# Coupled oscillator RK4 scan with a quantized gated feed-forward and normalized residual

A Trainium2 kernel in raw Bass, and a series of changes to it. Each change is traced through the code, then its result is given.

A setup block unpacks the FP4 feed-forward weights and splits them and the coupling matrix into high and low F16 parts. The main block runs 16 blocks of 16 RK4 steps, four stages a step: ACT takes tanh of the state, PE forms the coupling products in PSUM, and DVE writes the local terms to PSUM slots of their own and reduces these and the products to the next state. Between scan stages the engines work through a fixed schedule that runs the feed-forward, norm and residual of earlier blocks from `hist`. Order between the engines of the main block comes from semaphores in two sets, `even` and `odd`, used by alternate blocks. Pool clears the set of the previous block with `sem_clear` once its waits are past, and reports that through `other_cleared`, on which DVE waits in step 12.

## The inputs

The reference program's inputs, by name, type and shape:

~~~text
x: float32 [8, 256, 512]
cond_2048: float32 [8, 512]
L0_cond_coupling: float32 [512, 512]
L0_cond_bias: float32 [512]
L0_ffn_gate_up_packed: int32 [2816, 64]
L0_ffn_gate_up_scales: float16 [4, 2816]
L0_ffn_down_packed: int32 [512, 176]
L0_ffn_down_scales: float16 [11, 512]
~~~

## The kernel

This version passes the check below.

~~~python
from contextlib import ExitStack
import numpy as np
import concourse.bass as bass
from concourse import mybir
F32 = mybir.dt.float32
F16 = mybir.dt.float16
I32 = mybir.dt.int32
ALU = mybir.AluOpType
ACT = mybir.ActivationFunctionType
AX = mybir.AxisListType
B, T, N = 8, 256, 512
I = 1408
P = 128
KT = N // P
HC = KT // 2
HB = HC * B
STEPS = 16
BLOCKS = T // STEPS
STAGES = 4 * STEPS
HS = STEPS // 2
TOK = STEPS * B
UNITS = I // P
UW = 2 * KT * P + N
COPIES = 2
DT, EPSILON, ALPHA, BETA, CLAMP = 0.01, 0.08, 0.7, 0.8, 20.0
S = 65536.0
CH = DT / 2
AH = CH * EPSILON
COEF = [CH, 2 * CH, CH / 3]
STAGE_COEF = [0, 0, 1, 2]
def linear_parts():
    r, p, q1, q2, q3, q4, one = np.eye(7)
    a, b = AH, BETA
    p2 = p + a * (q1 + ALPHA * one - b * p)
    p3 = p + a * (q2 + ALPHA * one - b * p2)
    p4 = p + 2 * a * (q3 + ALPHA * one - b * p3)
    p_next = (-p + p2 + 2 * p3 + p4 + a * (q4 + ALPHA * one - b * p4)) / 3
    return np.stack([q1 + CH * (r - p), q1 + CH * (r - p2), q1 + 2 * CH * (r - p3),
                     (-q1 + q2 + 2 * q3 + q4 + CH * (r - p4)) / 3, p_next])
BY_R, BY_P, BY_Q1, BY_Q2, BY_Q3, BY_Q4, BY_ONE = range(7)
P_SHIFT = ALPHA / BETA
def shifted_parts():
    linear = linear_parts()
    linear[:, BY_ONE] += linear[:, BY_P] * P_SHIFT
    linear[-1, BY_ONE] -= P_SHIFT
    assert abs(linear[-1, BY_ONE]) < 1e-12 and linear[-1, BY_R] == 0
    return linear
LINEAR = shifted_parts()
ROWS = len(LINEAR) - 1
SUM_R_PARTS = ROWS * KT
BY_OWN = [float(x) for x in LINEAR[-1]]
P_UNIT = BY_OWN[BY_Q4]
P_ROW = [float(LINEAR[i, BY_P] * P_UNIT) for i in range(ROWS)]
P_SUM = [1.0, BY_OWN[BY_P] / (BY_OWN[BY_Q3] / P_UNIT), 1.0, BY_OWN[BY_Q3] / P_UNIT]
assert abs(P_SUM[1] * P_SUM[3] * P_UNIT / BY_OWN[BY_Q1] - 1) < 2.0 ** -23
assert abs(P_SUM[3] * P_UNIT / BY_OWN[BY_Q2] - 1) < 2.0 ** -23
CUBE = [-COEF[STAGE_COEF[i]] / (3 * S * S) for i in range(4)]
SHIFT = [(COEF[STAGE_COEF[i]] + LINEAR[i, BY_Q1 + i]) / CUBE[i] for i in range(4)]
W_SCALE = 64.0
H_SCALE = 2.0 ** -9
Y_SCALE = W_SCALE * H_SCALE
UNPACK_BUFS = 3
FP4_BITS = 2.0 ** 14
EPS = 1e-6
LOCALS = STEPS * 27
FFN_FIRST = 2
GU_PARTS = 4
DOWN_PARTS = 4
DOWN_LAG = 5
START_LATE = 4
CATCH_UP = 6
def ffn_schedule(late, catch_up):
    gate_ups = [(u, j) for u in range(UNITS) for j in range(2 * GU_PARTS * KT)]
    downs = [(u, j) for u in range(UNITS) for j in range(2 * DOWN_PARTS)]
    down_cost = N // 2 // P
    even = (len(gate_ups) + down_cost * (len(downs) - 2 * DOWN_PARTS)) / STAGES
    at, done, budget, s = {}, {}, 0.0, FFN_FIRST
    while gate_ups or downs:
        if s >= FFN_FIRST + late + catch_up:
            budget += even
        elif s >= FFN_FIRST + late:
            budget += even * (late + catch_up) / catch_up
        while gate_ups or downs:
            down_now = downs and s >= done.get(downs[0][0], s) + DOWN_LAG
            if not (down_now or gate_ups) or budget < (down_cost if down_now else 1):
                break
            u, j = (downs if down_now else gate_ups).pop(0)
            at.setdefault(s, []).append(("down" if down_now else "gate_up", u, j))
            budget -= down_cost if down_now else 1
            if not down_now and j == 2 * GU_PARTS * KT - 1:
                done[u] = s
        s += 1
    return at, done
class Schedule:
    def __init__(self, late, catch_up):
        self.pe, gate_up = ffn_schedule(late, catch_up)
        self.silu = {s + 1: u for u, s in gate_up.items()}
        self.h32 = {s + 2: u for u, s in gate_up.items()}
        self.hh = {s + 3: u for u, s in gate_up.items()}
        self.hl = {s + 4: u for u, s in gate_up.items()}
        self.norm_sum = max(self.pe) + 1
        self.norm_root = self.norm_sum + 1
        busy = set(self.h32) | set(self.hl) | {s + STAGES for s in (*self.h32, *self.hl)}
        free = [s for s in range(self.norm_sum + 3, 2 * STAGES) if s not in busy]
        self.norm_out = {s: n for n, s in enumerate(free[:KT])}
        self.end = max(self.norm_out) + 1
    def rest(self):
        return [{s: x for s, x in part.items() if s >= STAGES} for part in
                (self.pe, self.silu, self.h32, self.hh, self.hl)] + [self.norm_sum]
SCHEDULE = Schedule(0, 0)
FIRST_SCHEDULE = Schedule(START_LATE, CATCH_UP)
assert FIRST_SCHEDULE.rest() == SCHEDULE.rest()
assert UNITS % 2 == 1
class Signals:
    def __init__(self, new, tag, parity):
        self.parity = parity
        made = []
        def sem(name):
            made.append(new(f"{name}_{tag}"))
            return made[-1]
        self.q_ready = sem("q_ready")
        self.tanh_hi = sem("tanh_hi")
        self.tanh_32 = sem("tanh_32")
        self.tanh_lo = sem("tanh_lo")
        self.products = sem("products")
        self.local = sem("local")
        self.clipped = sem("clipped")
        self.other_cleared = sem("other_cleared")
        self.sum_r_ready = sem("sum_r_ready")
        self.drive_lo = sem("drive_lo")
        self.drive_hi = sem("drive_hi")
        self.xh_ready = sem("xh_ready")
        self.xl_ready = sem("xl_ready")
        self.gu_ready = sem("gu_ready")
        self.silu_ready = sem("silu_ready")
        self.h32_ready = sem("h32_ready")
        self.hh_ready = sem("hh_ready")
        self.hl_ready = sem("hl_ready")
        self.down_done = sem("down_done")
        self.sumsq_ready = sem("sumsq_ready")
        self.rinv_ready = sem("rinv_ready")
        self.out_ready = sem("out_ready")
        self.xres_in = sem("xres_in")
        self.osb_free = sem("osb_free")
        self.range = range(made[0].num, made[-1].num + 1)
        assert len(self.range) == len(made)
def program(nc, x, drive, cond_t, coupling_t, bias_t, packed, scales, out):
    ctx = ExitStack()
    def sb(name, shape, dt=F32):
        return ctx.enter_context(nc.sbuf_tensor(name, shape, dt))
    def sem(name):
        return ctx.enter_context(nc.semaphore(name))
    with ctx:
        coup = sb("coup", [P, KT, N])
        wscan = sb("wscan", [P, 3, 2, KT, N], F16)
        hist = sb("hist", [P, KT, STEPS, B])
        q_raw = sb("q_raw", [P, KT, B])
        q_stage = [sb(f"q_stage{i}", [P, KT, B]) for i in (2, 3, 4)]
        p_state = sb("p_state", [P, KT, B])
        p_part = [sb(f"p_part{i}", [P, KT, B]) for i in range(4)]
        th = [sb(f"th{i}", [P, KT, 2, B], F16) for i in range(2)]
        t32 = sb("t32", [P, KT, B])
        q_sq = sb("q_sq", [P, KT, B])
        q_cub = sb("q_cub", [P, KT, B])
        constant = sb("constant", [P, ROWS, KT])
        sum_r = sb("sum_r", [P, STEPS, ROWS, KT, B])
        with_p = [sb(f"with_p{i}", [P, KT, B]) for i in range(ROWS)]
        with_q1 = [sb(f"with_q1_{i}", [P, KT, B]) for i in (1, 2, 3)]
        with_q2 = [sb(f"with_q2_{i}", [P, KT, B]) for i in (2, 3)]
        with_q3 = sb("with_q3", [P, KT, B])
        bias = sb("bias", [P, KT])
        dr = sb("dr", [P, STEPS, KT, B])
        wffn = sb("wffn", [P, UNITS, 2, UW], F16)
        raw = [sb(f"raw{i}", [P, UW], I32) for i in range(UNPACK_BUFS)]
        sc = [sb(f"sc{i}", [P, UW], F16) for i in range(UNPACK_BUFS)]
        nib = [sb(f"nib{i}", [P, UW], I32) for i in range(2)]
        w32 = [sb(f"w32_{i}", [P, UW]) for i in range(UNPACK_BUFS)]
        shift = sb("shift", [P, 1], I32)
        xh = [sb(f"xh{i}", [P, KT, TOK], F16) for i in range(2)]
        xl = [sb(f"xl{i}", [P, KT, TOK], F16) for i in range(2)]
        silu = [sb(f"silu{i}", [P, TOK]) for i in range(2)]
        h32 = [sb(f"h32_{i}", [P, TOK]) for i in range(2)]
        hh = [sb(f"hh{i}", [P, TOK], F16) for i in range(2)]
        hl = [sb(f"hl{i}", [P, TOK], F16) for i in range(2)]
        junk = sb("junk", [P, N])
        sumsq = sb("sumsq", [P, 1])
        meansq = sb("meansq", [P, 1])
        rinv = sb("rinv", [P, 1])
        mhalf = sb("mhalf", [P, 1])
        xres = sb("xres", [P, N])
        osb = sb("osb", [P, N])
        APART = 256
        scan_ps = ctx.enter_context(nc.psum_tensor("scan_ps", [P, 6 * APART], F32))
        gu_ps = [ctx.enter_context(nc.psum_tensor(f"gu_ps{i}", [P, 512], F32)) for i in range(2)]
        y_ps = [ctx.enter_context(nc.psum_tensor(f"y_ps{i}", [P, N], F32)) for i in range(2)]
        wide_prod, three = [], []
        for half in range(2):
            slots = scan_ps[:, half * 3 * APART:(half + 1) * 3 * APART].rearrange("p (k r) -> p k r", k=3)
            own = slots[:, :, 0:HB]
            wide_prod.append(slots[:, half:half + 2, 0:COPIES * HB].rearrange("p k (r e) -> p k r e", r=COPIES))
            three.append(own.rearrange("p k (c b) -> p c b k", b=B))
        local_ps = scan_ps[:, 2 * APART:4 * APART].rearrange("p (h r) -> p h r", h=2)[:, :, 0:HB]
        def halves(tile):
            return tile.rearrange("p (h c) b -> p h (c b)", h=2)
        scan_in = sem("scan_in")
        loaded = sem("loaded")
        coup_in = sem("coup_in")
        raw_in = [sem(f"raw_in{i}") for i in range(UNPACK_BUFS)]
        iota_done = sem("iota_done")
        setup_link = sem("setup_link")
        constants = sem("constants")
        coup_hi = sem("coup_hi")
        sums_set = sem("sums_set")
        dq_w32 = sem("dq_w32")
        dq_hi = sem("dq_hi")
        dq_lo = sem("dq_lo")
        stored = sem("stored")
        signals = [Signals(sem, "even", 0), Signals(sem, "odd", 1)]
        def wait_unit(engine, name, f, g, u):
            if u >= 2:
                engine.wait_ge(name(f), u - 1)
            elif g:
                engine.wait_ge(name(g), UNITS - 1 + u)
        def gate_up(pe, f, g, u, j):
            b = (u + f.parity) % 2
            half, r = divmod(j, GU_PARTS * KT)
            kt, which = divmod(r, GU_PARTS)
            part, tokens = ((0, xh), (0, xl), (1, xh), (1, xl))[which]
            col = (half * KT + kt) * P
            if j == 0:
                wait_unit(pe, lambda s: s.h32_ready, f, g, u)
            if u == 0 and half == 0 and which == 0:
                pe.wait_ge(f.xl_ready, kt + 1)
            i = nc.tensor.matmul(gu_ps[b][:, half * P:(half + 1) * P], wffn[:, u, part, col:col + P],
                                 tokens[f.parity][:, kt, :], start=(r == 0), stop=(r == GU_PARTS * KT - 1))
            if j == 2 * GU_PARTS * KT - 1:
                i.then_inc(f.gu_ready, 1)
        def down(pe, f, u, j):
            b = (u + f.parity) % 2
            if j == 0:
                pe.wait_ge(f.hl_ready, u + 1)
            which, half = divmod(j, 2)
            part, h = ((0, hh), (0, hl), (1, hh), (1, hl))[which]
            cols = slice(half * N // 2, (half + 1) * N // 2)
            i = nc.tensor.matmul(y_ps[f.parity][:, cols], h[b][:, :], wffn[:, u, part, 2 * KT * P:][:, cols],
                                 start=(u == 0 and j == 0), stop=(u == UNITS - 1 and which == DOWN_PARTS - 1),
                                 skip_group_check=True)
            if j == 2 * DOWN_PARTS - 1:
                i.then_inc(f.down_done, 1)
        def ffn_silu(act, f, g, u):
            b = (u + f.parity) % 2
            act.wait_ge(f.gu_ready, u + 1)
            wait_unit(act, lambda s: s.h32_ready, f, g, u)
            nc.scalar.activation(silu[b][:, :], gu_ps[b][:, 0:P], ACT.Silu,
                                 scale=1.0 / W_SCALE).then_inc(f.silu_ready, 1)
        def ffn_h32(dve, f, g, u):
            b = (u + f.parity) % 2
            dve.wait_ge(f.silu_ready, u + 1)
            wait_unit(dve, lambda s: s.hl_ready, f, g, u)
            nc.vector.scalar_tensor_tensor(h32[b][:, :], gu_ps[b][:, P:2 * P], H_SCALE / W_SCALE,
                                           silu[b][:, :], ALU.mult, ALU.mult).then_inc(f.h32_ready, 1)
        def ffn_hh(act, f, g, u):
            b = (u + f.parity) % 2
            act.wait_ge(f.h32_ready, u + 1)
            wait_unit(act, lambda s: s.down_done, f, g, u)
            nc.scalar.activation(hh[b][:, :], h32[b][:, :], ACT.Copy).then_inc(f.hh_ready, 1)
        def ffn_hl(dve, f, u):
            b = (u + f.parity) % 2
            dve.wait_ge(f.hh_ready, u + 1)
            nc.vector.tensor_tensor(hl[b][:, :], h32[b][:, :], hh[b][:, :], ALU.subtract).then_inc(f.hl_ready, 1)
        def hist_high(act, f, c):
            nc.scalar.activation(xh[f.parity][:, c, :], hist[:, c].rearrange("p t b -> p (t b)"), ACT.Copy,
                                 scale=1.0 / S).then_inc(f.xh_ready, 1)
        def hist_low(dve, f, c):
            dve.wait_ge(f.xh_ready, c + 1)
            nc.vector.scalar_tensor_tensor(xl[f.parity][:, c, :], hist[:, c].rearrange("p t b -> p (t b)"), 1.0 / S,
                                           xh[f.parity][:, c, :], ALU.mult, ALU.subtract).then_inc(f.xl_ready, 1)
        def norm_sum(act, f):
            act.wait_ge(f.down_done, UNITS)
            nc.scalar.activation(junk[:, :], y_ps[f.parity][:, :], ACT.Square,
                                 accum_out=sumsq[:, 0:1]).then_inc(f.sumsq_ready, 1)
        def norm_root(pool, f):
            pool.wait_ge(f.sumsq_ready, 1)
            nc.gpsimd.tensor_scalar(meansq[:, :], sumsq[:, :], 1.0 / N, EPS * Y_SCALE * Y_SCALE,
                                    ALU.mult, ALU.add).then_inc(f.rinv_ready, 1)
            pool.wait_ge(f.rinv_ready, 1)
            nc.gpsimd.tensor_tensor(rinv[:, :], meansq[:, :], mhalf[:, :], ALU.pow).then_inc(f.rinv_ready, 1)
        def norm_out(dve, f, n):
            if n == 0:
                dve.wait_ge(f.rinv_ready, 2)
                dve.wait_ge(f.xres_in, 16)
                dve.wait_ge(f.osb_free, 1)
            c = slice(n * P, (n + 1) * P)
            nc.vector.scalar_tensor_tensor(osb[:, c], y_ps[f.parity][:, c], rinv[:, 0:1], xres[:, c],
                                           ALU.mult, ALU.add).then_inc(f.out_ready, 1)
        def act_ffn(act, plan, f, g, s):
            if s in plan.silu:
                ffn_silu(act, f, g, plan.silu[s])
            if s in plan.hh:
                ffn_hh(act, f, g, plan.hh[s])
            if s == plan.norm_sum:
                norm_sum(act, f)
        def dve_ffn(dve, plan, f, g, s):
            if s in plan.h32:
                ffn_h32(dve, f, g, plan.h32[s])
            if s in plan.hl:
                ffn_hl(dve, f, plan.hl[s])
            if s in plan.norm_out:
                norm_out(dve, f, plan.norm_out[s])
        def pe_ffn(pe, plan, f, g, s):
            for kind, u, j in plan.pe.get(s, []):
                if kind == "gate_up":
                    gate_up(pe, f, g, u, j)
                else:
                    down(pe, f, u, j)
        def sum_drive(n, half, done):
            row, c = divmod(n, KT)
            steps = slice(half * HS, (half + 1) * HS)
            nc.scalar.activation(sum_r[:, steps, row, c, :], dr[:, steps, c, :], ACT.Identity,
                                 bias=constant[:, row, c:c + 1],
                                 scale=float(LINEAR[row, BY_R] * S)).then_inc(done, 1)
        def sp_store(sp, f, k):
            sp.wait_ge(f.out_ready, KT)
            sp.dma_start(x_rows(out, k), osb[:, :]).then_inc(stored, 16)
            sp.wait_ge(stored, 16)
            sp.sem_inc(stored, -16)
        def sp_residual(sp, f, k):
            sp.sem_inc(f.osb_free, 1)
            sp.dma_start(xres[:, :], x_rows(x, k)).then_inc(f.xres_in, 16)
        def x_rows(ap, k):
            return ap.rearrange("b (k t) n -> k t b n", t=STEPS)[k]
        with nc.Block() as block:
            @block.sync
            def _(sp):
                def load_unit(u):
                    b = u % UNPACK_BUFS
                    if u >= UNPACK_BUFS:
                        sp.wait_ge(dq_w32, u - UNPACK_BUFS + 1)
                    words = packed[u].unsqueeze(1)
                    sp.dma_start(raw[b][:, :], words.to_broadcast([P // 8, 8, UW])).then_inc(raw_in[b], 16)
                    sp.dma_start(sc[b][:, :], scales[u:u + 1, :].to_broadcast([P, UW])).then_inc(raw_in[b], 16)
                sp.dma_start(q_raw[:, :, :], cond_t).then_inc(scan_in, 16)
                sp.dma_start(bias[:, :], bias_t).then_inc(scan_in, 16)
                load_unit(0)
                for half in range(2):
                    sp.dma_start(dr[:, half * HS:(half + 1) * HS], drive[half]).then_inc(loaded, 16)
                load_unit(1)
                load_unit(2)
                sp.dma_start(coup[:, :, :], coupling_t).then_inc(coup_in, 16)
                for u in range(3, UNITS):
                    load_unit(u)
                sp.wait_ge(loaded, 32)
            @block.gpsimd
            def _(pool):
                nc.gpsimd.iota(shift[:, :], [[0, 1]], base=P - 1, channel_multiplier=-1).then_inc(iota_done, 1)
                nc.gpsimd.memset(mhalf[:, :], -0.5)
                for u in range(UNITS):
                    pool.wait_ge(dq_hi, u + 1)
                    nc.gpsimd.tensor_tensor(wffn[:, u, 1, :], w32[u % UNPACK_BUFS][:, :], wffn[:, u, 0, :],
                                            ALU.subtract).then_inc(dq_lo, 1)
            @block.scalar
            def _(act):
                nc.scalar.preload_act_table(ACT.Silu)
                act.wait_ge(loaded, 32)
                act.wait_ge(constants, ROWS)
                for n in range(SUM_R_PARTS):
                    sum_drive(n, 0, sums_set)
                for u in range(UNITS):
                    act.wait_ge(dq_w32, u + 1)
                    nc.scalar.activation(wffn[:, u, 0, :], w32[u % UNPACK_BUFS][:, :], ACT.Copy).then_inc(dq_hi, 1)
                    if u == 1:
                        act.wait_ge(coup_in, 16)
                        for n, coef in enumerate(COEF):
                            nc.scalar.activation(wscan[:, n, 0], coup[:, :, :], ACT.Copy,
                                                 scale=coef * S).then_inc(coup_hi, 1)
            @block.vector
            def _(dve):
                count = [0]
                def link(ins):
                    count[0] += 1
                    ins.then_inc(setup_link, 1)
                    dve.wait_ge(setup_link, count[0])
                dve.wait_ge(scan_in, 32)
                nc.vector.tensor_scalar(p_state[:, :, :], q_raw[:, :, :], -P_SHIFT, S / P_UNIT, ALU.add, ALU.mult)
                nc.vector.tensor_scalar(hist[:, :, STEPS - 1, :], q_raw[:, :, :], S, None, ALU.mult)
                for row in range(ROWS):
                    nc.vector.tensor_scalar(constant[:, row], bias[:, :], float(LINEAR[row, BY_R] * S),
                                            float(LINEAR[row, BY_ONE] * S), ALU.mult, ALU.add).then_inc(constants, 1)
                dve.wait_ge(constants, ROWS)
                dve.wait_ge(iota_done, 1)
                link(nc.vector.tensor_scalar(shift[:, :], shift[:, :], 7, 2, ALU.bitwise_and,
                                             ALU.logical_shift_left))
                link(nc.vector.tensor_copy(q_raw[:, :, :], hist[:, :, STEPS - 1, :]))
                def unpack(u):
                    b = u % UNPACK_BUFS
                    bits = nib[u % 2]
                    dve.wait_ge(raw_in[b], 32 * (u // UNPACK_BUFS + 1))
                    link(nc.vector.tensor_scalar(bits[:, :], raw[b][:, :], shift[:, 0:1], -(1 << 28),
                                                 ALU.logical_shift_left, ALU.bitwise_and))
                    link(nc.vector.tensor_scalar(bits[:, :], bits[:, :], 3, 0x8E000000 - (1 << 32),
                                                 ALU.arith_shift_right, ALU.bitwise_and))
                    fp4 = bits[:, :].bitcast(F16).rearrange("p (n two) -> p n two", two=2)[:, :, 1]
                    if u >= UNPACK_BUFS:
                        dve.wait_ge(dq_lo, u - UNPACK_BUFS + 1)
                    nc.vector.scalar_tensor_tensor(w32[b][:, :], fp4, FP4_BITS * W_SCALE, sc[b][:, :],
                                                   ALU.mult, ALU.mult).then_inc(dq_w32, 1)
                for u in range(UNPACK_BUFS + 1):
                    unpack(u)
                dve.wait_ge(sums_set, SUM_R_PARTS)
                for row in (0, 1):
                    nc.vector.scalar_tensor_tensor(with_p[row][:, :, :], p_state[:, :, :], P_ROW[row],
                                                   sum_r[:, 0, row], ALU.mult, ALU.add)
                for n, coef in enumerate(COEF):
                    dve.wait_ge(coup_hi, n + 1)
                    nc.vector.scalar_tensor_tensor(wscan[:, n, 1], coup[:, :, :], coef * S, wscan[:, n, 0],
                                                   ALU.mult, ALU.subtract)
                for u in range(UNPACK_BUFS + 1, UNITS):
                    unpack(u)
        def jobs(now, before, ffn, rest, s):
            here = []
            if rest and STAGES + s < SCHEDULE.end:
                here.append((SCHEDULE, before, now, STAGES + s))
            if ffn:
                here.append((SCHEDULE, now, before, s) if rest else (FIRST_SCHEDULE, now, None, s))
            return here
        def sp_block(sp, k, now, before, ffn, rest):
            if before:
                sp.wait_ge(before.sum_r_ready, 2 * SUM_R_PARTS)
            sp.dma_start(dr[:, 0:HS], drive[2 * k + 2]).then_inc(now.drive_lo, 16)
            if rest:
                sp_store(sp, before, k - 2)
            if ffn:
                sp_residual(sp, now, k - 1)
            sp.wait_ge(now.sum_r_ready, SUM_R_PARTS)
            sp.dma_start(dr[:, HS:STEPS], drive[2 * k + 3]).then_inc(now.drive_hi, 16)
        def pe_block(pe, now, before, ffn, rest):
            def couple(s, part, k_half, n_half, tanh_parts=2):
                w, t_in = STAGE_COEF[s % 4], th[s % 2]
                for c in range(HC):
                    for kt in range(k_half * HC, (k_half + 1) * HC):
                        cols = slice((n_half * HC + c) * P, (n_half * HC + c + 1) * P)
                        to = wide_prod[n_half][:, :, :, c * B:(c + 1) * B]
                        first = part == 1 and k_half == 0 and c == 0 and kt == 0
                        last = part == 0 and k_half == 1 and c == HC - 1 and kt == KT - 1
                        both = tanh_parts == 2
                        moving = t_in[:, kt, :, :].unsqueeze(2).to_broadcast([P, 2, COPIES, B])
                        i = nc.tensor.matmul(to if both else to[:, 0], wscan[:, w, part, kt, cols],
                                             moving if both else moving[:, 0],
                                             start=first, stop=last, skip_group_check=True)
                return i
            for s in range(STAGES):
                pe.wait_ge(now.tanh_hi, 2 * s + 1)
                couple(s, 1, 0, 0, 1)
                if s:
                    pe.wait_ge(now.q_ready, 2 * s)
                elif before:
                    pe.wait_ge(before.q_ready, 2 * STAGES)
                couple(s, 1, 0, 1, 1)
                pe.wait_ge(now.tanh_hi, 2 * s + 2)
                couple(s, 1, 1, 0, 1)
                pe.wait_ge(now.tanh_lo, 2 * s + 1)
                couple(s, 0, 0, 0)
                couple(s, 0, 0, 1)
                pe.wait_ge(now.tanh_lo, 2 * s + 2)
                couple(s, 0, 1, 0).then_inc(now.products, 1)
                couple(s, 1, 1, 1)
                couple(s, 0, 1, 1).then_inc(now.products, 1)
                for job in jobs(now, before, ffn, rest, s):
                    pe_ffn(pe, *job)
        def act_block(act, now, before, ffn, rest):
            for s in range(STAGES):
                q = q_raw if s % 4 == 0 else q_stage[s % 4 - 1]
                for half in range(2):
                    c = slice(half * HC, (half + 1) * HC)
                    if s:
                        act.wait_ge(now.q_ready, 2 * s - 1 + half)
                    elif before:
                        act.wait_ge(before.q_ready, 2 * STAGES - 1 + half)
                    nc.scalar.activation(th[s % 2][:, c, 0, :], q[:, c, :], ACT.Tanh,
                                         scale=1.0 / S).then_inc(now.tanh_hi, 1)
                    nc.scalar.activation(t32[:, c, :], q[:, c, :], ACT.Tanh,
                                         scale=1.0 / S).then_inc(now.tanh_32, 1)
                if ffn and s in (1, 2):
                    act.wait_ge(before.clipped, STEPS)
                    for c in range((s - 1) * HC, s * HC):
                        hist_high(act, now, c)
                if s == 1 and before:
                    act.wait_ge(before.drive_hi, 16)
                if s == 2 * SUM_R_PARTS:
                    act.wait_ge(now.drive_lo, 16)
                if s < 2 * SUM_R_PARTS and s % 2 == 1:
                    sum_drive(s // 2, 1, now.sum_r_ready)
                if s >= 2 * SUM_R_PARTS and s % 2 == 0:
                    sum_drive(s // 2 - SUM_R_PARTS, 0, now.sum_r_ready)
                for job in jobs(now, before, ffn, rest, s):
                    act_ffn(act, *job)
        def dve_block(dve, now, before, ffn, rest):
            linear = [with_p[0], with_q1[0], with_q2[0], with_q3]
            count = [0]
            def local(ins):
                count[0] += 1
                ins.then_inc(now.local, 1)
                return count[0]
            def add(to, x, factor, base):
                return local(nc.vector.scalar_tensor_tensor(to, x, factor, base, ALU.mult, ALU.add))
            def low_part(s, half):
                c = slice(half * HC, (half + 1) * HC)
                dve.wait_ge(now.tanh_32, 2 * s + 1 + half)
                nc.vector.tensor_tensor(th[s % 2][:, c, 1, :], t32[:, c, :], th[s % 2][:, c, 0, :],
                                        ALU.subtract).then_inc(now.tanh_lo, 1)
            def square(q):
                return local(nc.vector.tensor_tensor(q_sq[:, :, :], q, q, ALU.mult))
            def cube(i, q):
                return local(nc.vector.scalar_tensor_tensor(q_cub[:, :, :], q_sq[:, :, :], SHIFT[i], q,
                                                            ALU.add, ALU.mult))
            def cube_in(i):
                return local(nc.vector.scalar_tensor_tensor(local_ps, halves(q_cub[:, :, :]), CUBE[i],
                                                            halves(linear[i][:, :, :]), ALU.mult, ALU.add))
            def add_p(row, step):
                return add(with_p[row][:, :, :], p_state[:, :, :], P_ROW[row], sum_r[:, step % STEPS, row])
            def finish(s):
                i = s % 4
                q_next = q_raw if i == 3 else q_stage[i]
                for job in jobs(now, before, ffn, rest, s):
                    dve_ffn(dve, *job)
                if ffn and s in (1, 2):
                    for c in range((s - 1) * HC, s * HC):
                        hist_low(dve, now, c)
                dve.wait_ge(now.local, in_psum)
                for half in range(2):
                    dve.wait_ge(now.products, 2 * s + 1 + half)
                    nc.vector.tensor_reduce(q_next[:, half * HC:(half + 1) * HC, :], three[half], AX.X,
                                            ALU.add).then_inc(now.q_ready, 1)
            for t in range(STEPS):
                q1 = hist[:, :, (t - 1) % STEPS, :]
                q2, q3, q4 = (x[:, :, :] for x in q_stage)
                s = 4 * t
                if t == 0 and before:
                    dve.wait_ge(before.local, LOCALS)
                if t == HS:
                    dve.wait_ge(now.sum_r_ready, SUM_R_PARTS)
                if t == STEPS - 4 and before:
                    dve.wait_ge(now.other_cleared, 1)
                add_p(2, t)
                low_part(s, 0)
                if t:
                    dve.wait_ge(now.clipped, t)
                elif before:
                    dve.wait_ge(before.clipped, STEPS)
                squared = square(q1)
                low_part(s, 1)
                add_p(3, t)
                dve.wait_ge(now.local, squared)
                cubed = cube(0, q1)
                add(with_q1[0][:, :, :], q1, float(LINEAR[1, BY_Q1]), with_p[1][:, :, :])
                dve.wait_ge(now.local, cubed)
                in_psum = cube_in(0)
                finish(s)
                s = 4 * t + 1
                dve.wait_ge(now.q_ready, 2 * s)
                squared = square(q2)
                add(with_q1[1][:, :, :], q1, float(LINEAR[2, BY_Q1]), with_p[2][:, :, :])
                dve.wait_ge(now.local, squared)
                cubed = cube(1, q2)
                low_part(s, 0)
                dve.wait_ge(now.local, cubed)
                in_psum = cube_in(1)
                low_part(s, 1)
                p1 = add(p_part[0][:, :, :], p_state[:, :, :], P_SUM[0], q1)
                add(with_q1[2][:, :, :], q1, float(LINEAR[3, BY_Q1]), with_p[3][:, :, :])
                add(with_q2[0][:, :, :], q2, float(LINEAR[2, BY_Q2]), with_q1[1][:, :, :])
                finish(s)
                s = 4 * t + 2
                dve.wait_ge(now.q_ready, 2 * s)
                squared = square(q3)
                p2 = add(p_part[1][:, :, :], p_part[0][:, :, :], P_SUM[1], q2)
                dve.wait_ge(now.local, squared)
                cubed = cube(2, q3)
                low_part(s, 0)
                dve.wait_ge(now.local, cubed)
                in_psum = cube_in(2)
                low_part(s, 1)
                added = add(with_q2[1][:, :, :], q2, float(LINEAR[3, BY_Q2]), with_q1[2][:, :, :])
                p3 = add(p_part[2][:, :, :], p_part[1][:, :, :], P_SUM[2], q3)
                dve.wait_ge(now.local, added)
                add(with_q3[:, :, :], q3, float(LINEAR[3, BY_Q3]), with_q2[1][:, :, :])
                finish(s)
                s = 4 * t + 3
                dve.wait_ge(now.q_ready, 2 * s)
                squared = square(q4)
                p4 = add(p_part[3][:, :, :], p_part[2][:, :, :], P_SUM[3], q4)
                dve.wait_ge(now.local, squared)
                cubed = cube(3, q4)
                low_part(s, 0)
                dve.wait_ge(now.local, p4)
                p_next = local(nc.vector.tensor_scalar(p_state[:, :, :], p_part[3][:, :, :],
                                                       (-CLAMP - P_SHIFT) * S / P_UNIT, (CLAMP - P_SHIFT) * S / P_UNIT,
                                                       ALU.max, ALU.min))
                dve.wait_ge(now.local, cubed)
                in_psum = cube_in(3)
                low_part(s, 1)
                dve.wait_ge(now.local, p_next)
                if t + 1 == HS:
                    dve.wait_ge(now.sum_r_ready, KT)
                if t + 1 == STEPS:
                    dve.wait_ge(now.sum_r_ready, SUM_R_PARTS + KT)
                add_p(0, t + 1)
                finish(s)
                if t + 1 == HS:
                    dve.wait_ge(now.sum_r_ready, 2 * KT)
                if t + 1 == STEPS:
                    dve.wait_ge(now.sum_r_ready, 2 * SUM_R_PARTS)
                add_p(1, t + 1)
                dve.wait_ge(now.q_ready, 2 * s + 2)
                if ffn and t == 0:
                    dve.wait_ge(now.xl_ready, KT)
                nc.vector.tensor_scalar(hist[:, :, t, :], q_raw[:, :, :], -CLAMP * S, CLAMP * S,
                                        ALU.max, ALU.min).then_inc(now.clipped, 1)
            assert count[0] == LOCALS
        def pool_block(pool, now, before, ffn, rest):
            for s in range(STAGES):
                for plan, f, _, at in jobs(now, before, ffn, rest, s):
                    if at == plan.norm_root:
                        norm_root(pool, f)
            if before:
                pool.wait_ge(now.clipped, HS)
                pool.wait_ge(now.xres_in, 16)
                pool.wait_ge(now.down_done, 2)
                pool.wait_ge(now.drive_lo, 16)
                if rest:
                    pool.wait_ge(before.out_ready, KT)
                nc.gpsimd.sem_clear(before.range)
                pool.sem_inc(now.other_cleared, 1)
        def sp_tail(sp, now, before):
            sp_store(sp, before, BLOCKS - 2)
            sp_residual(sp, now, BLOCKS - 1)
            sp_store(sp, now, BLOCKS - 1)
            sp.wait_ge(before.drive_hi, 16)
        def pe_tail(pe, now, before):
            for s in range(STAGES, SCHEDULE.end):
                pe_ffn(pe, SCHEDULE, before, now, s)
            for s in range(SCHEDULE.end):
                pe_ffn(pe, SCHEDULE, now, before, s)
        def act_tail(act, now, before):
            act.wait_ge(before.clipped, STEPS)
            for c in range(KT):
                hist_high(act, now, c)
            for s in range(STAGES, SCHEDULE.end):
                act_ffn(act, SCHEDULE, before, now, s)
            for s in range(SCHEDULE.end):
                act_ffn(act, SCHEDULE, now, before, s)
        def dve_tail(dve, now, before):
            for c in range(KT):
                hist_low(dve, now, c)
            for s in range(STAGES, SCHEDULE.end):
                dve_ffn(dve, SCHEDULE, before, now, s)
            for s in range(SCHEDULE.end):
                dve_ffn(dve, SCHEDULE, now, before, s)
        def pool_tail(pool, now, before):
            norm_root(pool, before)
            norm_root(pool, now)
        even, odd = signals
        with nc.Block() as block:
            @block.sync
            def _(sp):
                sp_block(sp, 0, even, None, ffn=False, rest=False)
                sp_block(sp, 1, odd, even, ffn=True, rest=False)
                with sp.Fori(1, BLOCKS // 2) as pair:
                    sp_block(sp, 2 * pair, even, odd, ffn=True, rest=True)
                    sp_block(sp, 2 * pair + 1, odd, even, ffn=True, rest=True)
                sp_tail(sp, even, odd)
            @block.tensor
            def _(pe):
                pe_block(pe, even, None, ffn=False, rest=False)
                pe_block(pe, odd, even, ffn=True, rest=False)
                with pe.Fori(1, BLOCKS // 2):
                    pe_block(pe, even, odd, ffn=True, rest=True)
                    pe_block(pe, odd, even, ffn=True, rest=True)
                pe_tail(pe, even, odd)
            @block.scalar
            def _(act):
                act_block(act, even, None, ffn=False, rest=False)
                act_block(act, odd, even, ffn=True, rest=False)
                with act.Fori(1, BLOCKS // 2):
                    act_block(act, even, odd, ffn=True, rest=True)
                    act_block(act, odd, even, ffn=True, rest=True)
                act_tail(act, even, odd)
            @block.vector
            def _(dve):
                dve_block(dve, even, None, ffn=False, rest=False)
                dve_block(dve, odd, even, ffn=True, rest=False)
                with dve.Fori(1, BLOCKS // 2):
                    dve_block(dve, even, odd, ffn=True, rest=True)
                    dve_block(dve, odd, even, ffn=True, rest=True)
                dve_tail(dve, even, odd)
            @block.gpsimd
            def _(pool):
                pool_block(pool, even, None, ffn=False, rest=False)
                pool_block(pool, odd, even, ffn=True, rest=False)
                with pool.Fori(1, BLOCKS // 2):
                    pool_block(pool, even, odd, ffn=True, rest=True)
                    pool_block(pool, odd, even, ffn=True, rest=True)
                pool_tail(pool, even, odd)
def kernel(x, cond_2048, L0_cond_coupling, L0_cond_bias, L0_ffn_gate_up_packed, L0_ffn_gate_up_scales,
           L0_ffn_down_packed, L0_ffn_down_scales):
    import concourse.bacc as bacc
    from concourse.bass_utils import run_bass_kernel_spmd
    x = np.asarray(x)
    drive = x.reshape(B, 2 * BLOCKS, HS, KT, P).transpose(1, 4, 2, 3, 0)
    drive = np.concatenate([drive, drive[-2:]])
    gu = np.asarray(L0_ffn_gate_up_packed).reshape(2, UNITS, P, KT, P // 8).transpose(1, 4, 0, 3, 2)
    dn = np.asarray(L0_ffn_down_packed).reshape(N, UNITS, P // 8).transpose(1, 2, 0)
    packed = np.concatenate([gu.reshape(UNITS, P // 8, 2 * KT * P), dn], axis=2)
    gus = np.asarray(L0_ffn_gate_up_scales).reshape(KT, 2, UNITS, P).transpose(2, 1, 0, 3)
    scales = np.concatenate([gus.reshape(UNITS, 2 * KT * P), np.asarray(L0_ffn_down_scales)], axis=1)
    arrays = {
        "x": x,
        "drive": drive,
        "cond_t": np.asarray(cond_2048).reshape(B, KT, P).transpose(2, 1, 0),
        "coupling_t": np.asarray(L0_cond_coupling).reshape(N, KT, P).transpose(2, 1, 0),
        "bias_t": np.asarray(L0_cond_bias).reshape(KT, P).T,
        "packed": packed,
        "scales": scales,
    }
    arrays = {name: np.ascontiguousarray(a) for name, a in arrays.items()}
    nc = bacc.Bacc("TRN2", target_bir_lowering=False, num_devices=1)
    args = [nc.dram_tensor(name, a.shape, mybir.dt.from_np(a.dtype), kind="ExternalInput").ap()
            for name, a in arrays.items()]
    out = nc.dram_tensor("out", (B, T, N), F32, kind="ExternalOutput").ap()
    program(nc, *args, out)
    r = run_bass_kernel_spmd(nc, [arrays], core_ids=[0])
    return r.results[0]["out"]
~~~

## The check

Each version is built for the chip and then run in the instruction-level simulator with its race detector on. The run must end, and the outputs must be finite and agree with the reference within bounds. A version can fail by a data race (a PSUM bank conflict among them), a semaphore race, a deadlock, NaN or inf, wrong values, a read of memory that it has not written, or a refusal by the build. The simulator fills memory that was never written with NaN and refuses most reads of bytes that still belong to an earlier tile.

## Change 1, to the kernel above

~~~diff
--- before.py
+++ after.py
@@ -650,6 +650,9 @@
             for s in range(SCHEDULE.end):
                 act_ffn(act, SCHEDULE, now, before, s)
         def dve_tail(dve, now, before):
+            dve.wait_ge(before.q_ready, 2 * STAGES)
+            nc.vector.tensor_scalar(hist[:, :, STEPS - 1, :], q_raw[:, :, :], -CLAMP * S, CLAMP * S,
+                                    ALU.max, ALU.min).then_inc(before.clipped, 1)
             for c in range(KT):
                 hist_low(dve, now, c)
             for s in range(STAGES, SCHEDULE.end):
@@ -665,7 +668,7 @@
             def _(sp):
                 sp_block(sp, 0, even, None, ffn=False, rest=False)
                 sp_block(sp, 1, odd, even, ffn=True, rest=False)
-                with sp.Fori(1, BLOCKS // 2) as pair:
+                for pair in range(1, BLOCKS // 2):
                     sp_block(sp, 2 * pair, even, odd, ffn=True, rest=True)
                     sp_block(sp, 2 * pair + 1, odd, even, ffn=True, rest=True)
                 sp_tail(sp, even, odd)
@@ -673,7 +676,7 @@
             def _(pe):
                 pe_block(pe, even, None, ffn=False, rest=False)
                 pe_block(pe, odd, even, ffn=True, rest=False)
-                with pe.Fori(1, BLOCKS // 2):
+                for _ in range(1, BLOCKS // 2):
                     pe_block(pe, even, odd, ffn=True, rest=True)
                     pe_block(pe, odd, even, ffn=True, rest=True)
                 pe_tail(pe, even, odd)
~~~

The change makes dve_tail wait on before.q_ready, write the last step of hist again from q_raw and increment before.clipped, and it replaces the SP and PE Fori loops by Python loops. Two things are to be checked: whether the reads of hist by hist_high in act_tail are ordered against that write, and whether the unrolled streams match the other engines' loops in every wait and increment.

`act_tail` waits with `act.wait_ge(before.clipped, STEPS)` for 16. `before` is odd there, and the 16 clips of block 15 already supply that count; the added write makes 17. So `hist_high` is not ordered against the added write.

`range(1, BLOCKS // 2)` gives 7 trips, as `Fori` does, and SP and PE wait on the same constants in each, so the unrolled streams match.

The added write also meets an earlier write. `dve_block` ends with `dve.wait_ge(now.q_ready, 2 * s + 2)`, which is 128 at s = 63, and then clips into `hist[:, :, t, :]` with t = 15. The tail waits for the same 128, supplied by the reduces of stage 63 ahead of that clip. The Trainium skill's VectorE page says the flush between VectorE ops is no data-visibility fence, so the two writes of `hist` race. This pair is met first: the second clip stands directly behind the first, while `hist_high` needs the first to complete. Both clips store the same bytes, so a chip would hold the right values; the ordering rule is broken.

Verdict: it fails with a data race.

Result: the version failed with a data race.

~~~text
RaceCondition: Single-core race (core 0)
WRITE(hist) without proper synchronization with prior op WRITE(hist) which is DVE instruction #11754, but this WRITE is only synchronized with DVE instructions through #11752.
Prior Instruction I-53099 : DVE TensorScalarPtr wait:S[q_ready_odd]>=128 out=[dt.float32@hist_set+120:[[512, 128], [128, 4], [1, 8]]] in=[dt.float32@q_raw_set:[[32, 128], [1, 32]], -1310720, 1310720] op0=AluOpType.max reverse0=False op1=AluOpType.min reverse1=False apply_transpose=False is_tensor_scalar_addr=False is_scalar_tensor_tensor=False is_tensor_tensor_scan=False negate_second_output=False  update:S[clipped_odd]++1
[cut]
~~~

## Change 2, to the kernel above

~~~diff
--- before.py
+++ after.py
@@ -51,9 +51,8 @@
 BY_OWN = [float(x) for x in LINEAR[-1]]
 P_UNIT = BY_OWN[BY_Q4]
 P_ROW = [float(LINEAR[i, BY_P] * P_UNIT) for i in range(ROWS)]
-P_SUM = [1.0, BY_OWN[BY_P] / (BY_OWN[BY_Q3] / P_UNIT), 1.0, BY_OWN[BY_Q3] / P_UNIT]
-assert abs(P_SUM[1] * P_SUM[3] * P_UNIT / BY_OWN[BY_Q1] - 1) < 2.0 ** -23
-assert abs(P_SUM[3] * P_UNIT / BY_OWN[BY_Q2] - 1) < 2.0 ** -23
+P_SUM = [BY_OWN[BY_P] * P_UNIT / BY_OWN[BY_Q1], BY_OWN[BY_Q1] / BY_OWN[BY_Q2],
+         BY_OWN[BY_Q2] / BY_OWN[BY_Q3], BY_OWN[BY_Q3] / BY_OWN[BY_Q4]]
 CUBE = [-COEF[STAGE_COEF[i]] / (3 * S * S) for i in range(4)]
 SHIFT = [(COEF[STAGE_COEF[i]] + LINEAR[i, BY_Q1 + i]) / CUBE[i] for i in range(4)]
 W_SCALE = 64.0
~~~

The change computes the four P_SUM factors as ratios of successive BY_OWN weights, the first one multiplied by P_UNIT, and drops the two assertions on the earlier factors. Two things are to be checked: whether the chain through p_part gives p_state its BY_OWN weight and q1 to q4 their BY_OWN weights divided by P_UNIT, and whether the result keeps the unit of p_state that P_ROW and the clamp bounds assume.

`add(to, x, factor, base)` forms x * factor + base. The chain is `p_state` * `P_SUM[0]` + q1, then that times `P_SUM[1]` + q2, times `P_SUM[2]` + q3, times `P_SUM[3]` + q4. With Q1 to Q4 for the `BY_OWN` weights and `P_UNIT` = Q4, q4 gets 1 and q3 gets Q3/Q4. For q2 the product is (Q2/Q3)(Q3/Q4) = Q2/Q4, and for q1 it telescopes to Q1/Q4. `p_state` gets `BY_OWN[BY_P]` * Q4/Q1 * Q1/Q4 = `BY_OWN[BY_P]`. Each q weight is exactly its `BY_OWN` weight over `P_UNIT`, so the removed assertions, which guarded approximations, have nothing left to guard.

The setup stores `p_state` as (q - `P_SHIFT`) * `S / P_UNIT`, and the q tiles carry `S`. Dividing the q weights by `P_UNIT` while `p_state` keeps its plain weight yields the next state in `S / P_UNIT` again. The clamp bounds carry `* S / P_UNIT`, and `P_ROW` multiplies by `P_UNIT`, so both read the unit that the chain produces.

Verdict: it passes the check.

Result: the version passed the check.

## Change 3, to the kernel above

~~~diff
--- before.py
+++ after.py
@@ -681,7 +681,7 @@
             def _(act):
                 act_block(act, even, None, ffn=False, rest=False)
                 act_block(act, odd, even, ffn=True, rest=False)
-                with act.Fori(1, BLOCKS // 2):
+                for _ in range(1, BLOCKS // 2):
                     act_block(act, even, odd, ffn=True, rest=True)
                     act_block(act, odd, even, ffn=True, rest=True)
                 act_tail(act, even, odd)
@@ -689,7 +689,7 @@
             def _(dve):
                 dve_block(dve, even, None, ffn=False, rest=False)
                 dve_block(dve, odd, even, ffn=True, rest=False)
-                with dve.Fori(1, BLOCKS // 2):
+                for _ in range(1, BLOCKS // 2):
                     dve_block(dve, even, odd, ffn=True, rest=True)
                     dve_block(dve, odd, even, ffn=True, rest=True)
                 dve_tail(dve, even, odd)
@@ -697,7 +697,7 @@
             def _(pool):
                 pool_block(pool, even, None, ffn=False, rest=False)
                 pool_block(pool, odd, even, ffn=True, rest=False)
-                with pool.Fori(1, BLOCKS // 2):
+                for _ in range(1, BLOCKS // 2):
                     pool_block(pool, even, odd, ffn=True, rest=True)
                     pool_block(pool, odd, even, ffn=True, rest=True)
                 pool_tail(pool, even, odd)
~~~

The change replaces the Fori loops of the ACT, DVE and Pool streams by Python loops of the same range, while SP and PE keep theirs. Two things are to be checked: whether the unrolled and looped streams agree in every wait and increment on even and odd, and whether each sem_clear in pool_block stays ordered between one block's last wait and the next increment on that set.

`Fori(1, BLOCKS // 2)` and `range(1, BLOCKS // 2)` both make 7 trips; with two blocks in front and two per trip, every engine runs 16. `act_block`, `dve_block` and `pool_block` take no loop variable. Their wait values are constants such as `2 * s - 1 + half`, and `count = [0]` restarts in each call, so an unrolled copy holds the waits and increments of a looped trip.

Pool clears `before.range` after `now.clipped` 8, `now.xres_in` 16, `now.down_done` 2, `now.drive_lo` 16 and `before.out_ready` 4. So the clear follows the stage 0 to 2 waits on the old set, SP's store and `sum_r_ready` waits, the waits of units 0 and 1 on the old units, and `norm_out`.

Afterwards `pool.sem_inc(now.other_cleared, 1)` releases DVE at t = 12. From there `q_ready` leads ACT to its last `sum_drive` in stage 62, `sum_r_ready` reaches 32, and SP may raise the cleared set's `drive_lo`. ACT needs `before.q_ready` 127 first, PE follows ACT's tanh, and DVE follows its own wait. The clear stays between uses.

Verdict: it passes the check.

Result: the version passed the check.

## Change 4, on top of change 2

~~~diff
--- before.py
+++ after.py
@@ -538,8 +538,6 @@
                     dve.wait_ge(before.local, LOCALS)
                 if t == HS:
                     dve.wait_ge(now.sum_r_ready, SUM_R_PARTS)
-                if t == STEPS - 4 and before:
-                    dve.wait_ge(now.other_cleared, 1)
                 add_p(2, t)
                 low_part(s, 0)
                 if t:
~~~

The change removes the wait on now.other_cleared that dve_block makes at t == STEPS - 4, and leaves the increment in pool_block. Two things are to be checked: whether each engine's next increment of a semaphore in before.range is ordered after the sem_clear in pool_block, and whether no wait in the following block can pass on a count left from that set's earlier use.

In block 1 Pool clears the even set after `now.clipped`, `now.xres_in`, `now.down_done` and `now.drive_lo` of odd, then increments odd `other_cleared`. The removed wait was the reader of that count. With it, the clear preceded DVE's stage 48, hence the later `q_ready` counts, hence ACT's `sum_drive` in stage 62, hence odd `sum_r_ready` 32.

SP opens block 2 with `sp.wait_ge(before.sum_r_ready, 2 * SUM_R_PARTS)`, which is 32 on odd, and then issues the DMA into `dr` that increments `now.drive_lo` of even by 16. ACT's 32 increments now depend on the scan and on DMAs, none of them on Pool's clear. So `drive_lo` of even is raised with no order after `sem_clear`. ACT, PE and DVE raise even semaphores equally unordered, but only after the first reduce of stage 63; SP's DMA is released in stage 62 and comes first.

For leftover counts, block 0 left even `q_ready` at 128 and `drive_lo` at 16. Block 2's early waits on `q_ready` are not ordered after the clear either; `norm_out` in stage 10, with its wait on `rinv_ready`, is the first there to wait on Pool. On a chip a clear that lands after SP's increment erases it, and ACT's wait for `drive_lo` 16 stays unmet.

Verdict: it fails with a semaphore race.

Result: the version failed with a semaphore race.

~~~text
SemaphoreRace: SP (I-302) increments semaphore 124:drive_lo_even from 0 to 16 but is not ordered after Pool (I-19121), which cleared it: on hardware the increment may land before that and be discarded.
~~~
